# A change to a kernel

A Trainium2 kernel in raw Bass. Each change is traced through the code before it is run; then its result is given, and at the end why.

## The inputs

The reference program's inputs, by name, type and shape:

~~~text
x: float32 [2, 1024, 256]
ctx_768: float32 [2, 154, 192]
L0_attn_Wq: float32 [256, 256]
L0_attn_bq: float32 [256]
L0_attn_Wk: float32 [256, 256]
L0_attn_bk: float32 [256]
L0_attn_Wv: float32 [256, 256]
L0_attn_bv: float32 [256]
L0_attn_Wf: float32 [256, 256]
L0_attn_bf: float32 [256]
L0_xattn_Wq: float32 [256, 256]
L0_xattn_bq: float32 [256]
L0_xattn_Wk: float32 [192, 256]
L0_xattn_bk: float32 [256]
L0_xattn_Wv: float32 [192, 256]
L0_xattn_bv: float32 [256]
L0_xattn_Wo: float32 [256, 256]
L0_xattn_bo: float32 [256]
L0_ffn_router_w: float32 [256, 8]
L0_ffn_w1: float32 [8, 256, 704]
L0_ffn_v1: float32 [8, 256, 704]
L0_ffn_w2: float32 [8, 704, 256]
L0_ffn_bias: float32 [256]
L1_attn_W_qkv: float32 [256, 768]
L1_attn_b_qkv: float32 [768]
L1_attn_W_out: float32 [256, 256]
L1_attn_b_out: float32 [256]
L1_xattn_wq: float32 [256, 256]
L1_xattn_bq: float32 [256]
L1_xattn_wk: float32 [192, 256]
L1_xattn_bk: float32 [256]
L1_xattn_wv: float32 [192, 256]
L1_xattn_bv: float32 [256]
L1_xattn_wo: float32 [256, 256]
L1_xattn_bo: float32 [256]
L1_ffn_g1: float32 [256]
L1_ffn_Wq: float32 [256, 256]
L1_ffn_Wdkv: float32 [256, 128]
L1_ffn_Wuk: float32 [128, 256]
L1_ffn_Wuv: float32 [128, 256]
L1_ffn_Wo: float32 [256, 256]
L1_ffn_g2: float32 [256]
L1_ffn_gate_w: float32 [256, 8]
L1_ffn_w1: float32 [8, 256, 512]
L1_ffn_w2: float32 [8, 512, 256]
~~~

## The kernel

This version passes the check below. Parts that the changes do not touch are left out, as marked.

~~~python
from contextlib import ExitStack
import numpy as np
import concourse.bass as bass
from concourse import mybir
F32 = mybir.dt.float32
BF16 = mybir.dt.bfloat16
I32 = mybir.dt.int32
U32 = mybir.dt.uint32
ACT = mybir.ActivationFunctionType
ALU = mybir.AluOpType
AX = mybir.AxisListType
ds = bass.ds
P = 128
NB, S, D = 2, 1024, 256
# ... lines 15 to 33 left out
NPLACE = 4
def wait(eng, sem, value, start=0):
    if isinstance(value, int) and value <= 0:
        return
    eng.wait_ge(sem, start + value)
def hold(eng, sem, value, marker):
    eng.wait_ge(sem, value)
    eng.sem_inc(marker, 1)
def attention_steps(mode, keys):
    steps = []
    for qh in range(2):
        blocks = range(-(-keys // P))
        if mode == "bwd":
            blocks = [b for b in reversed(blocks) if b >= 4 * qh]
        elif mode in ("fwd", "causal"):
            blocks = [b for b in blocks if b < 4 * qh + 4]
        blocks = list(blocks)
        for kb in blocks:
            c0, c1, diag = 0, 512, None
            d = kb - 4 * qh
            if mode in ("fwd", "causal") and d >= 0:
                c0, diag = d * P, d * P
            if mode == "bwd" and d < 4:
# ... lines 57 to 77 stand in the diff
        for kind, left in kinds.items():
            if left:
                eng, us, lag, needs = tasks[kind, left[0]]
                needs = [x for x in needs if x in tasks]
                if all(x in end for x in needs):
                    start = max([free.get(eng, 0.0)] + [end[x] for x in needs])
                    ready.append((start, eng, (kind, left[0])))
        first = min(ready)
        near = [x for x in ready if x[1] == first[1] and x[0] <= first[0] + 0.1]
        start, eng, key = max(near, key=lambda x: tail_of(x[2]))
        _, us, lag, _ = tasks[key]
        free[eng] = start + us
        end[key] = start + us + lag
        order.setdefault(eng, []).append(key)
        kinds[key[0]].pop(0)
    return order, max(free.values())
class SelfAttention:
# ... lines 95 to 130 left out
    def plan(self):
        score = [sum(0.03 + max(0.05, w / 2400) + (0.06 if diag is not None else 0) for _ in range(HG))
# ... lines 133 to 244 left out
class CrossAttention:
    LEAD = 8.0
    def __init__(self, name, clip, q_scr, n):
# ... lines 248 to 252 left out
        kinds = ("F", "S") if clip else ("S",)
        self.parts = [(kind, n) for n in range(self.tiles) for kind in kinds]
# ... lines 255 to 363 left out
def build_decoder(nc, a, out):
    stack = ExitStack()
    with stack:
        words = 52900
        arena = stack.enter_context(nc.sbuf_tensor("arena", [P, words], F32))
# ... lines 369 to 371 left out
        def sem(name):
            if name not in sems:
                sems[name] = stack.enter_context(nc.semaphore(name))
            return sems[name]
        top = [0]
        def take(n):
            top[0] += n
            assert top[0] <= words, top[0]
            return arena[:, top[0] - n:top[0]]
        x_tok = take(NT * D).rearrange("p (t d) -> p t d", t=NT)
        ident = take(P)
        identb = take(P // 2).bitcast(BF16)
        mask_right = take(P // 2).bitcast(BF16)
        mask_left = take(P // 2).bitcast(BF16)
        lower = take(P // 2).bitcast(BF16)
        onesb = take(P // 2).bitcast(BF16)
# ... lines 388 to 393 stand in the diff
        tile_expert = take(NTILE).bitcast(I32)
        tile_no = take(NTILE)
        wslots = [take(2576) for _ in range(2)]
        tok_base = top[0]
        o_tok = take(NT * D)
        ats_base = top[0]
        ats = take(TPB * D).rearrange("p (t d) -> p t d", t=TPB)
        att = take(TPB * D).rearrange("p (t c q) -> p t c q", t=TPB, c=DC)
        w2_low = arena[:, tok_base:top[0]]
        r_tok = take(TPB * D).rearrange("p (t d) -> p t d", t=TPB)
        xts_flat = take(DC * S)
# ... lines 405 to 448 left out
        places = w2_high[:, 0:NPLACE * 768].bitcast(BF16).rearrange("p (s k t) -> p s k t", s=NPLACE, k=3)
        rest = arena[:, rest_base:rest_base + NPLACE * 512].rearrange("p (s t) -> p s t", s=NPLACE)
# ... lines 451 to 467 left out
        stage_done = sem("stage_done")
# ... lines 469 to 496 left out
        def load_weights(sp, n):
            if n < len(wdefs):
                for dst, src in wdefs[n]:
                    sp.dma_start(dst, src, allow_slow_non_contiguous=True).then_inc(sem(f"weights{n}"), 16)
        def weights_ready(eng, n):
            eng.wait_ge(sem(f"weights{n}"), 16 * len(wdefs[n]))
        def setup_pool(pool):
            c0 = sem("const_base")
# ... lines 505 to 509 left out
            nc.gpsimd.memset(eps_col, 1e-5)
# ... lines 511 to 531 left out
        def setup_sp(sp):
            load_weights(sp, 0)
        stages.append(("setup", {"pool": setup_pool, "sp": setup_sp}))
        def load_queries(sp, at, g):
            s, i = at.groups[g]
            row = 0
            for n, _ in PARTS:
                sp.dma_start(q_all[s][row:row + 16 * n, i].rearrange("r c h t -> r c (h t)"),
                             at.q_scr[s, i // NB, i % NB].rearrange("c (r h) t -> r c (h t)", h=HG)[0:16 * n])\
                    .then_inc(sem(f"att_ld{g}"), 16)
                row += 16 * n
        def load_group(sp, at, g):
            s, i = at.groups[g]
            q, k = stk[g % 3]
            done = sem(f"att_ld{g % 3}")
# ... lines 547 to 555 left out
                        .then_inc(done, 16)
                row += 16 * n
            if at.alibi:
                sp.dma_start(q[STK:STK + 6].rearrange("r c h t -> r c (h t)"), a["alibi_q"][s, i]).then_inc(done, 16)
                sp.dma_start(k[STK:STK + 6, :, :], a["alibi_k"][s, i]).then_inc(done, 16)
        def load_first(sp, at):
            if at.keys < S:
                load_queries(sp, at, 0)
            else:
                load_group(sp, at, 0)
        def token_stage(name, wn, source, norm, rms, outs, w, x_out=True, h_rows=None, final=False,
# ... lines 567 to 572 stand in the diff
            units = []
            for half in range(n_halves):
                for o in outs:
                    if o[0] in ("latent", "logits"):
                        units.append((o[0], o, None, half))
                    elif o[0] in ("qk", "klat"):
                        units += [(o[0], o, f, half) for f in range(2)]
                    elif o[0] in ("v", "vlat"):
                        units += [(o[0], o, None, p) for p in (2 * half, 2 * half + 1)]
            per = len(units) // n_halves
            qk_no = {}
# ... lines 584 to 586 left out
            nqk = len(qk_no)
            lats = {u: n for n, u in enumerate(u for u, x in enumerate(units) if x[0] == "latent")}
            n_work = 2 if has_in else 4
            def make_plan():
                tasks = {}
                def task(eng, kind, n, us, lag, *needs):
                    tasks[kind, n] = (eng, us, lag, needs)
                normed = "norm" if rms is None else "rms"
                for h in range(0 if has_in else n_halves):
                    task("SP", "xin", h, 0.5, 2.5)
                if context:
                    task("SP", "cload", 0, 4.0, 3.0, ("xin", n_halves - 1))
                for p in range(n_pairs if has_in else 0):
                    if source == "proj":
# ... lines 601 to 606 left out
                    task("DVE", "add", p, 0.75 if source == "proj" else 1.9, 0.15, ("prj", p), ("load", p),
                         (normed if not norm else "norm", p - 4), ("more", p - 4))
                    task("DVE", "moments", p, 1.25, 0.15, ("add", p), ("square", p - 4))
                    if norm:
                        if source == "proj":
# ... lines 612 to 614 left out
                        task("DVE", "norm", p, 0.85 if source == "proj" else 1.1, 0.15, ("spread", p), ("root", p))
                    if rms is not None:
# ... lines 617 to 625 left out
                    if between_sp:
# ... lines 627 to 629 left out
                for u, (kind, o, f, part) in enumerate(units):
# ... lines 631 to 634 left out
                    task("PE", "unit", u, {"klat": 0.9, "vlat": 0.9, "logits": 1.6}.get(kind, 1.75), 0.2, *needs)
# ... lines 636 to 638 left out
                    elif u in qk_no:
                        before = [v for v, n in qk_no.items() if n == qk_no[u] - NPLACE]
# ... lines 641 to 649 left out
                if context:
                    context.tasks(task)
                return list_order(tasks)
# ... lines 653 to 658 left out
            def tr_row(u):
                return x_tok[:, u, :] if rms is None else h_row(u)
            def stored(n):
                return 32 * (n // NPLACE)
            def half_end(half):
                return per * (half + 1)
            plan, plan_us = make_plan()
            def load_xt(sp, half):
                sp.dma_start(xts_all[:, :, 512 * half:512 * half + 512],
                             a["xT"][:, 512 * half:512 * half + 512].rearrange("(c p) t -> p c t", p=P))\
                    .then_inc(t(f"xt_in{half}"), 16)
            def store_unit(sp, u):
                kind, o, f, half = units[u]
                n = qk_no[u]
                sp.wait_ge(t("third"), n + 1)
                for j in range(2):
# ... lines 675 to 681 stand in the diff
                for k in range(2):
                    sp.dma_start(gathered[:, k, ring(p), :],
                                 y_rows[1 + k * T + 256 * p:1 + k * T + 256 * p + 256, :]
                                 .rearrange("(t p) d -> p t d", p=P)).then_inc(t(f"rows{p % 4}"), 16)
            def store_rows(sp, p):
                rows = x_tok if rms is None else h_rows
                sp.wait_ge(t("xs" if rms is None else "h"), 2 * p + 2)
                sp.dma_start(x_rows[256 * p:256 * p + 256, :].rearrange("(t p) d -> p t d", p=P), rows[:, tiles(p), :])\
                    .then_inc(sem(f"{name}_rows_out"), 16)
            def store_out(sp, p):
                sp.wait_ge(t("xs"), 2 * p + 2)
# ... lines 693 to 699 stand in the diff
                for kind, n in plan.get("SP", []):
                    if kind == "xin":
# ... lines 702 to 717 stand in the diff
                    elif kind == "cstore":
# ... lines 719 to 728 stand in the diff
                pool.wait_ge(t("second"), n + 1)
                nc.gpsimd.tensor_tensor(places[:, s, 2, :], rest[:, s, :], places[:, s, 1, :],
                                        ALU.subtract).then_inc(t("third"), 1)
            def pool_norm(pool, p):
                hold(pool, t("mv"), 2 * p + 2, t("held_pool"))
                nc.gpsimd.tensor_scalar(rstd[:, 0, ring(p)], mv[:, 0, ring(p), 1], 1e-5, None, ALU.add)\
                    .then_inc(t("pool_n"), 1)
                pool.wait_ge(t("pool_n"), 2 * p + 1)
                nc.gpsimd.tensor_tensor(rstd[:, 0, ring(p)], rstd[:, 0, ring(p)], halves[:, 0:2], ALU.pow)\
                    .then_inc(t("pool_n"), 1)
            def pool_rms(pool, p):
# ... lines 740 to 756 left out
            def pool_prog(pool):
                for kind, n in plan.get("POOL", []):
# ... lines 759 to 766 left out
                    elif kind == "cthird":
                        context.pool_third(pool, n)
# ... lines 769 to 776 left out
            def act_att(act, p):
                act.wait_ge(t("tra_ps"), p + 1)
                wait(act, t("prj_ps"), p - 3)
                nc.scalar.activation(att[:, ring(p), :, :].rearrange("p t c q -> p (t c q)"),
                                     bank[p % 2][:, :], ACT.Copy).then_inc(t("att"), 1)
            def act_root(act, p):
                act.wait_ge(t("mv"), 2 * p + 2)
                nc.scalar.activation(rstd[:, 0, ring(p)], mv[:, 0, ring(p), 1], ACT.Sqrt,
                                     bias=eps_col[:, 0:1]).then_inc(t("root"), 1)
            def act_xts(act, p):
                act.wait_ge(t("trx_ps"), p + 1)
                if p >= 4:
                    act.wait_ge(t("work_ps"), half_end(p // 2 - 2))
                at0 = 256 * (p % 4)
                nc.scalar.activation(xts[:, :, at0:at0 + 256].rearrange("p c (t q) -> p c t q", t=2),
                                     bank[4 + p % 2][:, :].rearrange("p (t c q) -> p t c q", t=2, c=DC)
                                     .rearrange("p t c q -> p c t q"), ACT.Copy).then_inc(t("xts"), 1)
            def act_first(act, u):
                kind, o, f, half = units[u]
# ... lines 796 to 802 stand in the diff
                else:
                    nc.scalar.activation(places[:, s, 0, :], work_bank(u)[:, :], ACT.Copy).then_inc(t("first"), 1)
            def act_second(act, u):
                n = qk_no[u]
                s = n % NPLACE
                act.wait_ge(t("rest_u"), n + 1)
                nc.scalar.activation(places[:, s, 1, :], rest[:, s, :], ACT.Copy).then_inc(t("second"), 1)
            def act_latent(act, u):
                half = units[u][3]
                act.wait_ge(t("work_ps"), u + 1)
                if half >= 2:
# ... lines 814 to 819 stand in the diff
                    if kind == "rows":
                        stage_rows(act, n)
                    elif kind == "att":
                        act_att(act, n)
                    elif kind == "root":
                        act_root(act, n)
                    elif kind == "xts":
                        act_xts(act, n)
                    elif kind == "latent":
                        act_latent(act, n)
                    elif kind == "first":
# ... lines 831 to 833 left out
                    elif kind == "cfirst":
                        context.act_first(act, n)
                    elif kind == "csecond":
                        context.act_second(act, n)
            def pe_tra(pe, p):
                pe.wait_ge(t("ats"), p + 1)
                wait(pe, t("att"), p - 1)
# ... lines 841 to 845 left out
            def pe_prj(pe, p):
                pe.wait_ge(t("att"), p + 1)
                wait(pe, t("r"), p - 1)
# ... lines 849 to 853 left out
            def pe_trx(pe, p):
                pe.wait_ge(t("xs" if rms is None else "h"), 2 * p + 2)
                wait(pe, t("xts"), p - 1)
# ... lines 857 to 863 left out
            def pe_unit(pe, u):
# ... lines 865 to 867 left out
                if u % per == 0:
                    if has_in:
# ... lines 870 to 872 left out
                wait(pe, t("work_free"), u + 1 - n_work)
                xt = xts[:, :, half % 2 * 512:half % 2 * 512 + 512] if has_in else \
# ... lines 875 to 900 left out
            def pe_prog(pe):
                weights_ready(pe, wn)
                for kind, n in plan.get("PE", []):
# ... lines 904 to 911 left out
                    elif kind == "ckey":
                        context.pe_keys(pe, n)
                    elif kind == "cvalue":
                        context.pe_values(pe, n)
            def dve_add(dve, p):
# ... lines 917 to 921 left out
                if source == "proj":
# ... lines 923 to 944 left out
            def dve_norm(dve, p):
                if source == "comb":
# ... lines 947 to 963 left out
            def dve_unit(dve, u):
                kind, o, f, half = units[u]
                ps = work_bank(u)
                if kind == "latent":
                    dve.wait_ge(t("lat"), lats[u] + 1)
                    dve.wait_ge(t("work_free"), u)
                    dve.sem_inc(t("work_free"), 1)
                elif kind in ("qk", "klat"):
                    n = qk_no[u]
                    s = n % NPLACE
                    dve.wait_ge(t("work_ps"), u + 1)
                    dve.wait_ge(t("first"), n + 1)
                    wait(dve, t("third"), n + 1 - NPLACE)
                    bias = o[2] if kind == "qk" else None
                    if bias is None:
                        nc.vector.tensor_tensor(rest[:, s, :], ps[:, :], places[:, s, 0, :], ALU.subtract)\
                            .then_inc(t("rest_u"), 1)
                    else:
                        nc.vector.scalar_tensor_tensor(out=rest[:, s, :], in0=ps[:, :], scalar=bias[:, f:f + 1],
                                                       in1=places[:, s, 0, :], op0=ALU.add, op1=ALU.subtract)\
                            .then_inc(t("rest_u"), 1)
                    dve.wait_ge(t("rest_u"), n + 1)
                    dve.sem_inc(t("work_free"), 1)
# ... lines 987 to 1002 left out
            def dve_prog(dve):
                if wn is not None:
                    weights_ready(dve, wn)
                for kind, n in plan.get("DVE", []):
# ... lines 1007 to 1014 left out
                        dve_norm(dve, n)
                    elif kind == "again":
                        dve_moments(dve, n, 1, [x_tok[:, u, :] for u in (2 * n, 2 * n + 1)], t("xs"), 2 * n + 2, "mv2")
                    elif kind == "rms":
                        dve_rms(dve, n)
                    elif kind == "evict":
                        dve_unit(dve, n)
                    elif kind == "cclear":
                        context.dve_clear(dve)
                    elif kind == "cbias":
                        context.dve_bias(dve, n)
                    elif kind == "crest":
# ... lines 1027 to 1033 stand in the diff
        def load_context_rows(sp):
            ct = ats.rearrange("p t d -> p (t d)")[:, 0:2 * NB * SC].rearrange("p (c t) -> p c t", c=2)
            for c, n in enumerate((P, CW - P)):
                sp.dma_start(ct[0:n, c, :], a["ctxT"][c * P:c * P + n, :]).then_inc(sem("ctx_in"), 16)
        class ContextPart:
            def __init__(self, wn):
                self.wn = wn
                self.ct = ats.rearrange("p t d -> p (t d)")[:, 0:2 * NB * SC].rearrange("p (c t) -> p c t", c=2)
                self.vx = o_tok.rearrange("p (l g b n w) -> p l g b n w", l=2, g=4, b=NB, n=2)
                self.rows = (P, CW - P)
                self.n_tok = NB * SC
                self.kunits = [(l, f) for l in range(2) for f in range(2)]
                self.vunits = [(l, b, kb) for l in range(2) for b in range(NB) for kb in range(2)]
            def t(self, n):
                return sem(f"ctx_{n}")
            def tasks(self, task):
# ... lines 1050 to 1061 left out
            def load(self, sp):
                load_context_rows(sp)
                load_weights(sp, self.wn)
                sp.dma_start(x_tok, a["x"].rearrange("b (t p) d -> p (b t) d", p=P)).then_inc(sem("x_loaded"), 16)
            def store(self, sp, n):
                t, (l, f) = self.t, self.kunits[n]
                sp.wait_ge(t("third"), n + 1)
                for j in range(2):
                    for b in range(NB):
                        sp.dma_start(kx_scr[l][f, :, j * NB + b, :].rearrange("(k r) t -> r k t", k=3),
                                     parts[j * 64:j * 64 + 64, n % 2, :, b * SC:b * SC + SC])\
                            .then_inc(t(f"scr{n % 2}"), 16)
            def store_values(self, sp):
                t = self.t
                sp.wait_ge(t("v"), len(self.vunits))
                sp.wait_ge(t("columns"), 1 + HG)
# ... lines 1078 to 1083 stand in the diff
            def pe_keys(self, pe, n):
                t, ct, (l, f) = self.t, self.ct, self.kunits[n]
                if n == 0:
                    weights_ready(pe, self.wn)
                    pe.wait_ge(t("in"), 32)
                wait(pe, t("u"), n - 1)
                for c in range(2):
                    last = nc.tensor.matmul(bank[n % 2][:, 0:self.n_tok],
                                            w_ctx[l]["wk"][0:self.rows[c], c, f * P:f * P + P],
                                            ct[0:self.rows[c], c, :], start=(c == 0), stop=(c == 1))
                last.then_inc(t("k_ps"), 1)
            def pe_values(self, pe, n):
                t, ct, (l, b, kb) = self.t, self.ct, self.vunits[n]
                wait(pe, t("v"), n - 1)
# ... lines 1098 to 1110 left out
            def act_first(self, act, n):
                t, s = self.t, n % 2
                act.wait_ge(t("u"), n + 1)
                wait(act, t(f"scr{s}"), (n // 2) * 64)
# ... lines 1115 to 1136 left out
            def dve_bias(self, dve, n):
                t, s, (l, f) = self.t, n % 2, self.kunits[n]
                if n == 0:
                    weights_ready(dve, self.wn)
                wait(dve, t("third"), n - 1)
# ... lines 1142 to 1149 left out
            def dve_values(self, dve, n):
# ... lines 1151 to 1153 left out
                if kb == 0:
                    for g in range(4):
                        last = nc.vector.tensor_tensor(
                            vx[:, l, g, b, 0, :].rearrange("p (h w) -> p h w", h=HG)[:, :, 0:HD],
                            bank[2 + n % 2][:, 64 * g:64 * g + 64].rearrange("p (h w) -> p h w", h=HG),
                            bv[:, g], ALU.add)
                else:
                    for h in range(HG):
                        r0, r1 = 32 * h, 32 * h + FEW
                        last = nc.vector.tensor_tensor(
                            vx[r0:r1, l, :, b, 1, r0:r0 + HD],
                            bank[2 + n % 2][r0:r1, 0:64].rearrange("p (g w) -> p g w", g=4),
                            bv[r0:r1, :, h], ALU.add)
                last.then_inc(t("v"), 1)
        def add_bias(pool, n, row):
            weights_ready(pool, n)
            pool.wait_ge(sem("x_loaded"), 16)
            for p in range(0, NT, 4):
                nc.gpsimd.tensor_tensor(x_tok[:, p:p + 4, :], x_tok[:, p:p + 4, :],
                                        row.unsqueeze(1).to_broadcast([P, 4, D]), ALU.add)\
                    .then_inc(sem("bias_added"), 1)
        def load_context(sp, n):
            done = sem(f"context{n}")
            sp.dma_start(v_cross.rearrange("p g b n w -> p (g b n w)"), vx_scr[n]).then_inc(done, 16)
            for s in range(2):
                row = 0
                for n_parts, part in PARTS:
                    for r in range(n_parts):
                        sp.dma_start(k_all[s][row:row + 16, :, :, 0:SC].rearrange("p h i t -> p (h i) t"),
                                     kx_scr[n][s].rearrange("(r h) i t -> r (h i) t", h=HG)
                                     [16 * part:16 * part + 16]).then_inc(done, 16)
                        row += 16
                sp.dma_start(k_all[s][STK:STK + 3, :, :, 0:SC].rearrange("p h i t -> p (h i) t"),
                             a["ones_x"].rearrange("p i (h t) -> p (i h) t", t=SC)).then_inc(done, 16)
        def context_loaded(eng, n):
            eng.wait_ge(sem(f"context{n}"), 16 * 15)
        def self_attention_stage(at, bias=None, extra_sp=None):
            def t(n):
                return sem(f"att_{n}")
# ... lines 1193 to 1208 left out
            def sp_prog(sp):
# ... lines 1210 to 1236 left out
            def pool_prog(pool):
# ... lines 1238 to 1243 left out
                for j in range(4):
                    pool_split(pool, j)
                    if j == 0 and bias:
                        add_bias(pool, *bias)
# ... lines 1248 to 1252 left out
            def pe_max(pe, j, n):
# ... lines 1254 to 1262 left out
                wait(pe, t("taken"), turn - 1)
                dst = region(turn)
                dcol = {"fwd": width - P, "causal": width - P, "bwd": 0}.get(mode)
                pitch = {4: max(P, width if width in (P, 2 * P) else P), 2: 512, 1: 1024}[len(heads)]
                for n_h, h in enumerate(heads):
                    base = n_h * pitch
                    for lo in range(0, width, 512):
                        hi = min(width, lo + 512)
                        masked = on_pe and dcol is not None and lo <= dcol < hi
# ... lines 1272 to 1277 left out
            def pe_scores(pe, k, n):
# ... lines 1279 to 1288 left out
                wait(pe, t("p"), no - 2)
                width = c1 - c0
                for n_h, h in enumerate(heads):
                    b = bank[st_bank[no % 3]]
                    at0 = n_h * width
                    last = nc.tensor.matmul(b[:, at0:at0 + width], kk[0:rows, h, kb * P:kb * P + P],
                                            q[0:rows, qh, h, c0:c1], start=True, stop=diag is None)
                    if diag is not None:
# ... lines 1297 to 1300 left out
            def pe_values(pe, k):
                j, kb, c0, c1, diag, first, end = at.steps[k]
                g, qh = at.jobs[j]
                if first:
                    if qh == 0:
                        pe.wait_ge(t("vs"), g + 1)
                    wait(pe, t("o_sb"), j)
# ... lines 1308 to 1316 left out
            def pe_move_out(pe, j):
                turn = at.turn["OT", j]
                pe.wait_ge(t("o_sb"), j + 1)
                wait(pe, t("taken"), turn - 1)
# ... lines 1321 to 1323 left out
            def pe_prog(pe):
# ... lines 1325 to 1336 left out
            def act_prog(act):
                for k, (j, kb, c0, c1, diag, first, end) in enumerate(at.steps):
                    wait(act, t("pv"), k - 3)
# ... lines 1340 to 1347 left out
            def dve_max(dve, j, n):
# ... lines 1349 to 1352 left out
                if at.adds(j, n):
# ... lines 1354 to 1357 left out
                    wait(dve, t("taken"), turn - 1)
# ... lines 1359 to 1375 left out
            def dve_move_max(dve, j):
                turn = at.turn["MT", j]
                dve.wait_ge(t("a_ps"), turn + 1)
                wait(dve, t("m_parts"), j - 1)
                nc.vector.tensor_scalar(m_f2[j % 2][0:32, :], region(turn)[0:32, 0:P], -1.0, None, ALU.mult)\
                    .then_inc(t("taken"), 1)
            def pool_split(pool, j):
                m, parts = m_f2[j % 2], m_parts2[j % 2]
                pool.wait_ge(t("taken"), at.turn["MT", j] + 1)
                wait(pool, t(f"mld{j % 2}"), 48 * (j // 2))
# ... lines 1386 to 1409 left out
            def dve_prog(dve):
# ... lines 1411 to 1421 left out
            stages.append((at.name, {"sp": sp_prog, "pool": pool_prog, "pe": pe_prog, "act": act_prog, "dve": dve_prog}))
        def cross_attention_stage(at, bias=None):
            def t(n):
                return sem(f"att_{n}")
# ... lines 1426 to 1435 left out
            def place(j, n):
# ... lines 1437 to 1444 left out
            def sp_prog(sp):
# ... lines 1446 to 1453 left out
            def pool_split(pool, j):
# ... lines 1455 to 1463 left out
                wait(pool, t(f"mld{j % 2}"), 48 * (j // 2))
# ... lines 1465 to 1473 left out
            def pool_prog(pool):
# ... lines 1475 to 1477 left out
                for j in range(len(at.jobs)):
                    pool_split(pool, j)
                    if j == 1 and bias:
                        add_bias(pool, *bias)
            def pe_max(pe, j, n):
# ... lines 1483 to 1487 left out
                wait(pe, t("taken"), turn - 1)
# ... lines 1489 to 1492 left out
            def pe_scores(pe, j, n):
# ... lines 1494 to 1501 left out
                wait(pe, t("p"), no - 2)
# ... lines 1503 to 1512 left out
            def pe_values(pe, j, tail):
                g, qh = at.jobs[j]
                s, i = at.groups[g]
                values = v_cross[:, 2 * s + i // NB, i % NB, tail, :]
                if not tail:
                    wait(pe, t("o_sb"), j)
                if at.clip:
                    pe.wait_ge(t("clip"), j * at.tiles + HG + tail)
                else:
                    pe.wait_ge(t("p"), at.part(j, "S", HG - 1 + tail) + 1)
                if tail:
                    last = nc.tensor.matmul(bank[o_bank][:, :], values, place(j, HG), start=False, stop=True)
                else:
                    for h in range(HG):
                        last = nc.tensor.matmul(bank[o_bank][32 * h:32 * h + 32, :], values[:, 32 * h:32 * h + 32],
                                                place(j, h), start=True, stop=False)
# ... lines 1529 to 1533 left out
            def pe_move_out(pe, j):
                turn = at.turn["OT", j]
                pe.wait_ge(t("o_sb"), j + 1)
                wait(pe, t("taken"), turn - 1)
# ... lines 1538 to 1540 left out
            def pe_prog(pe):
# ... lines 1542 to 1554 left out
            def act_exp(act, j, n):
# ... lines 1556 to 1559 left out
                if kind == "F":
                    no_f = j * at.tiles + tile
                    wait(act, t("clip"), no_f - nf + 1)
                    nc.scalar.activation(floors[no_f % nf], src, ACT.Exp, bias=minus_clamp[:, 0:1], scale=QSCALE)\
                        .then_inc(t("p"), 1)
                else:
                    if tile == 0:
                        wait(act, t("pv"), 2 * (j - 2))
                    nc.scalar.activation(place(j, tile), src, ACT.Exp, scale=QSCALE).then_inc(t("p"), 1)
            def act_prog(act):
# ... lines 1570 to 1581 left out
            def dve_move_max(dve, j):
                turn = at.turn["MT", j]
                dve.wait_ge(t("a_ps"), turn + 1)
                wait(dve, t("m_parts"), j - 1)
# ... lines 1586 to 1591 left out
            def dve_clip(dve, j, n):
                dve.wait_ge(t("p"), at.part(j, "S", n) + 1)
                nc.vector.scalar_tensor_tensor(out=place(j, n), in0=place(j, n), scalar=1.0,
# ... lines 1595 to 1608 left out
            def dve_prog(dve):
# ... lines 1610 to 1620 left out
            stages.append((at.name, {"sp": sp_prog, "pool": pool_prog, "pe": pe_prog, "act": act_prog, "dve": dve_prog}))
        scratch = arena[:, route_base:route_base + 20 * NT * NX]
        def routing_stage(name, soft_all, before, experts, extra_sp=None):
            def t(n):
                return sem(f"route_{n}")
# ... lines 1626 to 1658 left out
            def dve_prog(dve):
# ... lines 1660 to 1665 left out
                for src, m, oh in ((lg, m1, oh1), (lg2, m2, oh2)):
# ... lines 1667 to 1671 left out
                    if oh is oh1:
# ... lines 1673 to 1739 left out
            def pe_prog(pe):
# ... lines 1741 to 1751 left out
            def act_prog(act):
# ... lines 1753 to 1755 left out
            def pool_prog(pool):
                nc.gpsimd.iota(count_i, pattern=[[1, P]], base=0, channel_multiplier=0)
                nc.gpsimd.iota(kt_i, pattern=[[1, 2 * NT]], base=0, channel_multiplier=0)
                nc.gpsimd.iota(spare_i, pattern=[[P, NTILE]], base=1 + 2 * T, channel_multiplier=1)
                nc.gpsimd.iota(lane_i, pattern=[[1, 1]], base=1, channel_multiplier=1).then_inc(t("iota"), 1)
                pool.wait_ge(t("iota"), 1)
                nc.gpsimd.tensor_copy(count_b, count_i).then_inc(t("counts"), 1)
                nc.gpsimd.tensor_copy(kt_f, kt_i).then_inc(t("counts"), 1)
                nc.gpsimd.tensor_copy(spare, spare_i).then_inc(t("counts"), 1)
                nc.gpsimd.tensor_copy(lane_f, lane_i).then_inc(t("counts"), 1)
                pool.wait_ge(sem(f"{before}_rows_out"), 16 * NT // 2)
# ... lines 1767 to 1773 stand in the diff
        def fetch_rows(name, n):
            nc.gpsimd.indirect_dma_start(
                out=fetched[:, n % 2, :], out_offset=None, in_=x_rows,
                in_offset=bass.IndirectOffsetOnAxis(ap=row_ids[:, 0, n:n + 1].bitcast(U32), axis=0))\
                .then_inc(sem(f"{name}_in{n % 2}"), 16)
        def expert_stage(name, gated, F, wu, w2, weights_wait, bias=None, extra_sp=None):
            def t(n):
                return sem(f"experts_{n}")
            nf = (F + P - 1) // P
            fw = [min(P, F - n * P) for n in range(nf)]
            half = F // 2 if F > 512 else F
# ... lines 1785 to 1795 left out
            def t_in(s):
                return sem(f"{name}_in{s}")
            def t_out(s):
                return sem(f"{name}_out{s}")
# ... lines 1800 to 1804 left out
            def release(pool, n):
                pool.wait_ge(t_out(n % 2), 16 * (n // 2 + 1))
                pool.sem_inc(t(f"free{n % 2}"), 1)
            def pool_prog(pool):
                for s in range(2):
                    pool.sem_inc(t(f"free{s}"), 1)
                for n in range(NTILE):
                    if n >= 4:
                        release(pool, n - 4)
                    if n + 2 < NTILE:
                        pool.wait_ge(t("xT_ps"), n + 1)
                        fetch_rows(name, n + 2)
                    if n >= 2:
                        scatter(pool, n - 2)
                    if bias and n == 4:
                        add_bias(pool, *bias)
                release(pool, NTILE - 4)
                scatter(pool, NTILE - 2)
                release(pool, NTILE - 3)
                scatter(pool, NTILE - 1)
            def sp_prog(sp):
                if extra_sp:
                    extra_sp(sp)
                for s in range(2):
                    sp.wait_ge(t_out(s), 16 * ((NTILE + 1 - s) // 2))
            def pe_xt(pe, n, s, n2):
                pe.wait_ge(t_in(s), 16 * (n2 + 1))
                wait(pe, t("xT"), n)
                for c in range(DC):
                    last = nc.tensor.transpose(bank[6][:, c * P:c * P + P], xin[:, s, c * P:c * P + P], ident)
                last.then_inc(t("xT_ps"), 1)
            def pe_up(pe, n, s):
                e = pe.value_load(tile_expert[0:1, ds(n, 1)], min_val=0, max_val=NX - 1)
                pe.wait_ge(t("xT"), n + 1)
                wait(pe, t("g" if gated else "h"), n)
                for w in range(2 if gated else 1):
                    if w == 1:
                        wait(pe, t("h"), n)
# ... lines 1843 to 1849 left out
            def pe_ht(pe, n):
                pe.wait_ge(t("h"), n + 1)
                wait(pe, t("hT"), n)
# ... lines 1853 to 1856 left out
            def pe_down(pe, n, s):
                e = pe.value_load(tile_expert[0:1, ds(n, 1)], min_val=0, max_val=NX - 1)
                pe.wait_ge(t("hT"), n + 1)
                wait(pe, t("y"), n, 1)
# ... lines 1861 to 1865 left out
            def pe_prog(pe):
                weights_wait(pe)
                pe.sem_inc(t("y_ps"), 1)
# ... lines 1869 to 1890 left out
            def act_xt(act, n, s):
                act.wait_ge(t("xT_ps"), n + 1)
                wait(act, t("up"), (n - 1) * up)
                nc.scalar.activation(xT[:, s, :, :].rearrange("p c q -> p (c q)"), bank[6][:, 0:D], ACT.Copy)\
                    .then_inc(t("xT"), 1)
            def act_hidden(act, n):
                act.wait_ge(t("up"), n * up + 1)
                if gated:
                    wait(act, t("h"), n)
# ... lines 1900 to 1902 left out
                else:
                    wait(act, t("hT_ps"), n)
                    nc.scalar.activation(hs, bank[0][:, 0:F], ACT.Silu).then_inc(t("h"), 1)
            def act_out(act, n, s, n2):
                act.wait_ge(t("y_ps"), 1 + n + 1)
                wait(act, t(f"free{s}"), n2, 1)
                nc.scalar.activation(yo[:, s, :], bank[7][:, 0:D], ACT.Copy).then_inc(t("y"), 1)
            def act_prog(act):
                act.sem_inc(t("y"), 1)
# ... lines 1912 to 1927 left out
            def dve_tile(dve, n, s):
                if gated:
                    dve.wait_ge(t("g"), n + 1)
                    dve.wait_ge(t("up"), n * up + 2)
                    wait(dve, t("hT_ps"), n)
# ... lines 1933 to 1936 left out
                dve.wait_ge(t("hT_ps"), n + 1)
                wait(dve, t("y_ps"), n - 1, 1)
                whole = F // P
                last = nc.vector.tensor_copy(hT[:, s, 0:whole, :].rearrange("p n q -> p (n q)"),
                                             psum[:, 2048:2048 + whole * P])
                if whole < nf:
                    last = nc.vector.tensor_copy(hT[0:fw[whole], s, whole, :],
                                                 psum[0:fw[whole], 2048 + whole * P:2048 + whole * P + P])
                last.then_inc(t("hT"), 1)
            def dve_prog(dve):
                dve_tile(dve, 0, 0)
# ... lines 1948 to 1954 stand in the diff
        v = weights(("mat", g("L0_attn_Wq")), ("mat", g("L0_attn_Wk")), ("mat", g("L0_attn_Wv")),
                    ("row", g("L0_attn_bv")), ("col", g("L0_attn_bq")), ("col", g("L0_attn_bk")))
        W["t0"] = dict(zip(("wq", "wk", "wv", "bv", "bq", "bk"), v))
        v = weights(("mat", g("L0_xattn_Wk")), ("mat", g("L0_xattn_Wv")), ("row", g("L0_xattn_bv")),
                    ("col", g("L0_xattn_bk")),
                    ("mat", g("L1_xattn_wk")), ("mat", g("L1_xattn_wv")), ("col", g("L1_xattn_bk")))
        w_ctx = [dict(zip(("wk", "wv", "bv", "bk"), v[0:4])), dict(zip(("wk", "wv", "bk"), v[4:7]))]
        bvx1 = floor_t.rearrange("p h q -> p (h q)")[:, 0:D]
        wdefs[-1].append((bvx1, g("L1_xattn_bv").partition_broadcast(P)))
        w_ctx[1]["bv"] = bvx1
        v = weights(("mat", g("L0_attn_Wf")), ("row", g("L0_attn_bf")), ("mat", g("L0_xattn_Wq")), ("col", g("L0_xattn_bq")))
# ... lines 1966 to 1989 left out
        def up_weights0(sp, first, end):
            for e in range(first, end):
                for w, src in enumerate((g("L0_ffn_w1"), g("L0_ffn_v1"))):
                    sp.dma_start(wu0[:, e, :, w, :], src[e].rearrange("(c p) f -> p c f", p=P)).then_inc(sem("up0"), 16)
            if end == NX:
                down_weights0(sp, (4, 5))
        def down_weights0(sp, chunks):
            for n in chunks:
                r = min(P, F0 - n * P)
                sp.dma_start(w2_0[n][0:r, :, :], g("L0_ffn_w2")[:, n * P:n * P + r, :].rearrange("e p d -> p e d"))\
                    .then_inc(sem("down0"), 16)
        def weights1(sp, e):
            sp.dma_start(wu1[:, e, :, 0, :], g("L1_ffn_w1")[e].rearrange("(c p) f -> p c f", p=P))\
                .then_inc(sem("up1"), 16)
            for n in range(4 if e == NX - 1 else 0):
                sp.dma_start(w2_1[n], g("L1_ffn_w2")[:, n * P:n * P + P, :].rearrange("e p d -> p e d"))\
                    .then_inc(sem("down1"), 16)
        def weights0_wait(pe):
            pe.wait_ge(sem("up0"), 16 * 2 * NX)
            pe.wait_ge(sem("down0"), 16 * 6)
        def weights1_wait(pe):
            pe.wait_ge(sem("up1"), 16 * NX)
            pe.wait_ge(sem("down1"), 16 * 4)
# ... lines 2013 to 2018 left out
        token_stage("t0", 0, "x", False, None,
                    [("qk", w["wq"], w["bq"], q_halves), ("qk", w["wk"], w["bk"], k_scr),
                     ("v", w["wv"], w["bv"])], w, following=at0, context=ContextPart(1))
        self_attention_stage(at0, (2, W["t1"]["brow"]), lambda sp: load_weights(sp, 2))
        w = W["t1"]
        token_stage("t1", 2, "proj", True, None, [("qk", w["wq"], w["bq"], q_halves)], w,
# ... lines 2025 to 2027 left out
        token_stage("t2", 3, "proj", True, None, [("logits", w["router"], logits)], w,
                    between_sp=lambda sp, p: up_weights0(sp, p, p + 1), next_weights=False)
        routing_stage("rt0", True, "t2", "ex0", lambda sp: down_weights0(sp, (0, 1, 2, 3)))
        expert_stage("ex0", True, F0, wu0, w2_0, weights0_wait, (4, W["t3"]["brow"]),
                     lambda sp: load_weights(sp, 4))
        w = W["t3"]
        token_stage("t3", 4, "comb", True, None,
# ... lines 2035 to 2038 left out
        token_stage("t4", 5, "proj", True, None, [("qk", w["wq"], w["bq"], q_halves)], w,
# ... lines 2040 to 2042 left out
        token_stage("t5", 6, "proj", True, w["g1"],
# ... lines 2044 to 2047 left out
        token_stage("t6", 7, "proj", False, w["g2"], [("logits", w["router"], logits)], w, x_out="add",
                    h_rows=v_tok.rearrange("p (t d) -> p t d", t=NT), between_sp=weights1)
        routing_stage("rt1", False, "t6", "ex1")
        expert_stage("ex1", False, F1, wu1, w2_1, weights1_wait)
        token_stage("t7", None, "comb", True, None, [], {}, x_out=False, final=True)
        family = {"t": "tok_", "c": "ctx_", "a": "att_", "x": "att_", "m": "att_", "r": "route_", "e": "experts_"}
        def run(eng, key):
            for n, (name, progs) in enumerate(stages):
                if n:
                    eng.wait_ge(stage_done, 5 * n)
                    if key == "pool":
                        kind = family.get(stages[n - 1][0][0])
                        for other, handle in sems.items():
                            if kind and other.startswith(kind):
                                eng.sem_clear(handle)
# ... lines 2063 to 2069 stand in the diff
            run(sp, "sp")
        @block.tensor
        def _(pe):
            run(pe, "pe")
        @block.scalar
        def _(act):
            run(act, "act")
        @block.vector
        def _(dve):
            run(dve, "dve")
        @block.gpsimd
# ... lines 2081 to 2130 left out
~~~

## The check

Each version is built for the chip and then run in the instruction-level simulator with its race detector on. The run must end, and the outputs must be finite and agree with the reference within bounds. A version can fail by a data race, a semaphore race, a deadlock, NaN or inf, wrong values, a read of memory that it has not written, or a refusal by the build. The simulator fills memory that was never written with NaN and refuses most reads of bytes that still belong to an earlier tile. The race detector takes semaphore waits and drains, with what follows from them, as order. Queue order serves between TensorE's matmuls and transposes, except in the row-tile case below; on another engine it does not order a compute instruction's write after an earlier compute instruction's read, whatever the distance. It also counts as data races, when nothing orders them, two engines on one PSUM bank and 32-partition quadrant, reads included; two matmuls from different row tiles of one tiling mode into one bank and quadrant; and two Pool instructions in which different Q7 cores both read or both write the same 16 partitions, the cores being counted from each operand's start partition. A wait on an engine's compute instruction covers its earlier compute instructions. Most reads of SBUF or PSUM bytes last written under another tensor's name are refused, padding included.

## Change 1, to the kernel above

~~~diff
--- before.py
+++ after.py
@@ -57,21 +57,24 @@
                 c1, diag = (d + 1) * P, d * P
             steps.append((qh, kb, min(kb * P, keys - P), c0, c1, diag, kb == blocks[0], kb == blocks[-1]))
     return steps
+def lag_of(tasks, key):
+    return tasks[key][2]
 def list_order(tasks):
     tail = {}
     def tail_of(key):
         if key not in tail:
-            tail[key] = 0.0
-            tail[key] = tasks[key][1] + tasks[key][2] + max([tail_of(x) for x in users[key]], default=0.0)
+            tail[key] = tasks[key][1] + max([lag + tail_of(x) for x, lag in users[key]], default=tasks[key][2])
         return tail[key]
     users = {key: [] for key in tasks}
+    kinds = {}
     for key, (eng, us, lag, needs) in tasks.items():
         for x in needs:
             if x in tasks:
-                users[x].append(key)
-    kinds = {}
-    for kind, n in tasks:
-        kinds.setdefault(kind, []).append(n)
+                users[x].append((key, lag_of(tasks, x)))
+        same = kinds.setdefault(key[0], [])
+        if same:
+            users[key[0], same[-1]].append((key, 0.0))
+        same.append(key[1])
     free, end, order = {}, {}, {}
     while any(kinds.values()):
         ready = []
@@ -388,6 +391,7 @@
         pick_max = take(P // 2).bitcast(BF16)
         minus_clamp = take(1)
         eps_col = take(1)
+        idle_col = take(1)
         halves = take(16)
         expert_rank = take(NT * NX).rearrange("p (t e) -> p t e", t=NT)
         gate_w = take(2 * NT).rearrange("p (k t) -> p k t", k=2)
@@ -567,6 +571,8 @@
                         early_sp=None, following=None, between_sp=None, next_weights=True, context=None):
             def t(n):
                 return sem(f"tok_{n}")
+            def out_sem(place):
+                return sem(f"{name}_out{place}")
             wo = w.get("wo")
             has_in = source != "x"
             n_pairs, n_halves = NT // 2, NT // 4
@@ -675,7 +681,7 @@
                     dst = o[-1][f, j, half // 2]
                     rows = dst[half % 2] if len(dst.shape) == 3 else dst[:, half % 2 * 512:half % 2 * 512 + 512]
                     sp.dma_start(rows.rearrange("(k r) t -> r k t", k=3),
-                                 places[j * 64:j * 64 + 64, n % NPLACE, :, :]).then_inc(t(f"scr{n % NPLACE}"), 16)
+                                 places[j * 64:j * 64 + 64, n % NPLACE, :, :]).then_inc(out_sem(n % NPLACE), 16)
             def load_rows(sp, p):
                 if p >= 4:
                     sp.wait_ge(t("r"), p - 3)
@@ -693,7 +699,7 @@
                 sp.dma_start(out[p // 4, p % 4 * 256:p % 4 * 256 + 256, :].rearrange("(t p) d -> p t d", p=P),
                              x_tok[:, tiles(p), :]).then_inc(t("out"), 16)
             def sp_prog(sp):
-                if wn is not None and has_in and next_weights:
+                if wn is not None and source == "proj" and next_weights:
                     load_weights(sp, wn + 1)
                 if early_sp:
                     early_sp(sp)
@@ -702,16 +708,19 @@
                         load_xt(sp, n)
                     elif kind == "load":
                         load_rows(sp, n)
+                        if n == 3 and wn is not None and next_weights:
+                            load_weights(sp, wn + 1)
                     elif kind == "keep":
-                        between_sp(sp, n)
                         store_rows(sp, n)
+                        if n + 1 < n_pairs:
+                            between_sp(sp, n)
                     elif kind == "final":
                         store_out(sp, n)
                     elif kind == "store":
                         store_unit(sp, n)
                     elif kind == "ahead":
                         for place in range(NPLACE):
-                            wait(sp, t(f"scr{place}"), stored(nqk // 2))
+                            wait(sp, out_sem(place), stored(nqk // 2))
                         load_first(sp, following)
                     elif kind == "cload":
                         context.load(sp)
@@ -719,10 +728,15 @@
                         context.store(sp, n)
                 if final:
                     sp.wait_ge(t("out"), 16 * n_pairs)
-                for place in range(NPLACE if nqk else 0):
-                    sp.wait_ge(t(f"scr{place}"), stored(nqk))
                 if context:
                     context.store_values(sp)
+            def sp_stored(sp):
+                for place in range(NPLACE if nqk else 0):
+                    sp.wait_ge(out_sem(place), stored(nqk))
+                if context:
+                    context.stored(sp)
+                if between_sp:
+                    between_sp(sp, n_pairs - 1)
             def pool_third(pool, u):
                 n = qk_no[u]
                 s = n % NPLACE
@@ -796,7 +810,7 @@
                 n = qk_no[u]
                 s = n % NPLACE
                 act.wait_ge(t("work_ps"), u + 1)
-                wait(act, t(f"scr{s}"), stored(n))
+                wait(act, out_sem(s), stored(n))
                 if kind == "qk" and o[2] is not None:
                     nc.scalar.activation(places[:, s, 0, :], work_bank(u)[:, :], ACT.Identity,
                                          bias=o[2][:, f:f + 1]).then_inc(t("first"), 1)
@@ -814,6 +828,8 @@
                     act.wait_ge(t("work_ps"), half_end(half - 2))
                 nc.scalar.activation(lat[:, half % 2, :], work_bank(u)[:, :], ACT.Copy).then_inc(t("lat"), 1)
             def act_prog(act):
+                if source == "comb":
+                    nc.scalar.activation(idle_col, eps_col[:, 0:1], ACT.Sqrt).then_inc(t("table"), 1)
                 if wn is not None:
                     weights_ready(act, wn)
                 for kind, n in plan.get("ACT", []):
@@ -1027,7 +1043,7 @@
                         context.dve_rest(dve, n)
                     elif kind == "cmove":
                         context.dve_values(dve, n)
-            progs = {"sp": sp_prog, "dve": dve_prog, "pool": pool_prog, "act": act_prog}
+            progs = {"sp": sp_prog, "dve": dve_prog, "pool": pool_prog, "act": act_prog, "sp_behind": sp_stored}
             if units or source == "proj":
                 progs["pe"] = pe_prog
             stages.append((name, progs))
@@ -1078,6 +1094,8 @@
                 for l in range(2):
                     sp.dma_start(vx_scr[l], self.vx[:, l].rearrange("p g b n w -> p (g b n w)"))\
                         .then_inc(t("vstored"), 16)
+            def stored(self, sp):
+                t = self.t
                 sp.wait_ge(t("vstored"), 16 * 2)
                 for s in range(2):
                     sp.wait_ge(t(f"scr{s}"), 16 * 4 * 2)
@@ -1767,7 +1785,7 @@
                 pool.wait_ge(t("x_id"), 1)
                 fetch_rows(experts, 0)
                 fetch_rows(experts, 1)
-            progs = {"dve": dve_prog, "pe": pe_prog, "act": act_prog, "pool": pool_prog}
+            progs = {"dve": dve_prog, "pe": pe_prog, "act": act_prog, "pool": pool_prog, "undrained": "pool"}
             if extra_sp:
                 progs["sp"] = extra_sp
             stages.append((name, progs))
@@ -1948,7 +1966,8 @@
                 with dve.Fori(0, (NTILE - 1) // 2) as i:
                     dve_tile(dve, 2 * i + 1, 1)
                     dve_tile(dve, 2 * i + 2, 0)
-            progs = {"sp": sp_prog, "pool": pool_prog, "pe": pe_prog, "act": act_prog, "dve": dve_prog}
+            progs = {"sp": sp_prog, "pool": pool_prog, "pe": pe_prog, "act": act_prog, "dve": dve_prog,
+                     "undrained": "pool"}
             stages.append((name, progs))
         g = a.get
         W = {}
@@ -2063,7 +2082,12 @@
                 if key in progs:
                     progs[key](eng)
                 if n + 1 < len(stages):
-                    eng.drain().then_inc(stage_done, 1)
+                    if key == progs.get("undrained"):
+                        eng.sem_inc(stage_done, 1)
+                    else:
+                        eng.drain().then_inc(stage_done, 1)
+                if f"{key}_behind" in progs:
+                    progs[f"{key}_behind"](eng)
         block = stack.enter_context(nc.Block())
         @block.sync
         def _(sp):
~~~

### Trace

1. The hunks in diff order.
 - `list_order`: tail weights change, and each task gains a zero-lag edge to the next of its kind. Only plan order moves.
 - `idle_col = take(1)`: one word more in the arena.
 - `out_sem(place)`: names `t0_out0` and so on. It replaces `tok_scr{place}` in `store_unit`, "ahead" and `act_first`.
 - `sp_prog`: for "comb" the next weights load after `load_rows` 3. `store_rows` now precedes `between_sp`, and the last `between_sp` moves away.
 - `sp_stored`: the final waits, `context.stored` and `between_sp(sp, n_pairs - 1)` run after SP's `stage_done` increment.
 - `act_prog`: a Sqrt into `idle_col` at the head of "comb" stages.
 - Routing and expert stages: `"undrained": "pool"`, a plain `sem_inc` in place of the Pool drain.
 - `run`: handles both new keys.

2. Can the new edges make `tail_of` recurse for ever? An edge runs from (kind, previous) to (kind, next). The scheduler does `kinds[key[0]].pop(0)` in that same order, so every earlier complete schedule already respected these edges. A cycle would have left `ready` empty before the change. `users[key[0], same[-1]]` is a key of `users`, since `same` holds the second key fields. `users[x]` now holds pairs, and its only reader unpacks pairs. Depth is bounded by the task path of one stage. No cycle arises.

3. Can the new order deadlock the engines? A task becomes ready only when all of its `needs` are in `end`, so each queue is a slice of one topological order. This holds as long as the needs match the waits. Example: `store_unit` waits `third >= n + 1`, and `act_first` for n = 4 waits for place 0 at 32, which is the two DMAs of store 0. Several `needs` lines are left out, so agreement is not fully checkable, but nothing printed contradicts it.

4. `out_sem` counts. Each store gives two increments of 16, so `stored(n) = 32 * (n // 4)` holds. In t0, two qk outputs, two f and four halves make nqk = 16. Place 0 serves n = 0, 4, 8, 12 and ends at 128 = `stored(16)`. "ahead" waits for `stored(8)` = 64 per place. Could store 8 help to meet that 64 early? Store 8 needs `third >= 9`, hence `act_first` n = 8, which waited for place 0 at 64. So every increment of stores 0 and 4 landed first. The Trainium skill's page on DMA warns that two DMAs in flight on one semaphore confuse intermediate values; here only the full sum of both is used. Closed.

5. Is a semaphore cleared while `sp_stored` waits on it? In stage n + 1 Pool clears names starting with `tok_` after t0. `t0_out0` does not start with `tok_`. `ctx_vstored` and `ctx_scr0` start with `ctx_`, and the preceding name "t0" maps to `tok_`. With the old `tok_scr` names, waits behind `stage_done` would have raced the clear; the rename closes that. Expert names are `ex0_out0`, so nothing collides. Because `out_sem` is never cleared it must be fresh per stage, and `name` differs per token stage. The number of semaphores rises by four for each storing stage after the first, against the 256 on the core, of which some are reserved; the total cannot be formed from the printed lines.

6. Does the next stage read DRAM scratch too early? `k_scr` loads for at0 are issued by SP after `sp_stored`, since both run in `run(sp, "sp")`. The group 0 load by "ahead" is issued behind the `stored(nqk // 2)` wait, as before. `load_context` also runs on an SP program after `context.stored` has waited for `vstored` 32 and `scr` 128. These reads are ordered.

7. SBUF sources of the late stores: `places` in `w2_high`, `vx` on `o_tok`, and the context `parts`. Could at0 overwrite them while SP still waits? Work fed by group 0 can start before SP goes on, since group 0 was loaded in t0. Whether early PE, ACT, DVE or Pool work of at0 writes those regions depends on lines left out (buffer views and the head of Pool's program). `add_bias` writes `x_tok`, which no late store reads. This place remains possible but unshown.

8. The last `between_sp`. For t2, p = 7 calls `up_weights0(sp, 7, 8)`, and `down_weights0(sp, (4, 5))` follows when `end == NX`. `up0` reaches 16·2·NX and `down0` gets its six with the routing stage's four chunks. For t6, e = 7 adds `up1` and four `down1`. The experts wait for these sums in `weights0_wait` and `weights1_wait`. Issue moves later, past `store_rows`, so no earlier reader of the destinations loses protection. Previously these DMAs were not awaited before the stage end either, so overlap with routing is not new. Closed.

9. Weights on "comb". t3 has wn = 4: `load_weights(sp, 5)` now follows `load_rows` 3 and is still issued once, in front of t4's `weights_ready(pe, wn)`. t7 has wn None and the guard stops it. Could a "proj" stage reach "load" and issue twice? `load_rows` gathers `y_rows`, the experts' output, while `dve_add` weighs "proj" by `prj`. The task lines are left out, but a need that names no task is dropped. No double load is shown.

10. The Sqrt. Input `eps_col` is written by Pool's memset in setup, with drains and `stage_done` between. Output `idle_col` is [P, 1] fp32 in SBUF and nobody reads it. The writes in t3 and t7 are stages apart. `tok_table` is incremented and never waited on; ACT's drain precedes Pool's clear. The default bias is already used by the `Silu` call. Legal and ordered.

11. Undrained Pool in routing. The iotas are awaited by `pool.wait_ge(t("iota"), 1)`. The four copies increment `route_counts`; their waiters are in left-out lines, and those engines drain. Then the two fetches complete on `ex0_in`, awaited by `pe_xt`. Does Pool's clear of `route_` come too early? It comes after 5·n of `stage_done`, thus after the drained waiters.

12. Undrained Pool in experts. The scatters are covered by SP: `sp.wait_ge(t_out(s), 16 * ((NTILE + 1 - s) // 2))` stands before SP's drain, so t3's gather of `y_rows` is ordered. `add_bias` at n == 4 writes `x_tok` with the engine itself, and t3's DVE then updates `x_tok`. The Trainium skill's page on PSUM says a sequencer increment is no completion signal, so `sem_inc(stage_done)` alone would not cover it. Two things may: scatters 3 onward are issued on Pool after the add and awaited by SP, and a wait on an engine's compute instruction covers its earlier compute instructions; also `bias_added` exists outside every cleared family, though no waiter for it is printed. Under the check's order rule the scatter path closes this, provided that a DMA issued by Pool counts as its instruction.

13. `stage_done` itself: each engine adds one per stage after waiting for 5·n, so no increment of a later stage can fill the count. SP's wait for the next stage comes after its behind part, which waits only on DMAs already issued. No cycle.

14. Weighing: no certain fault is found. The riskiest new access is DVE's update of `x_tok` in t3 after Pool's undrained `add_bias`, closed by SP's `t_out` waits on later scatters. Next is at0 running beside t0's last stores, which rests on unseen buffer maps. If either fails, it fails as a data race. The forecast is a pass.

Verdict before the run: it passes the check (chance of passing: 66 in 100).

### Result

The version failed with a data race.

~~~text
RaceCondition: Single-core race (core 0)
READ(arena) without proper synchronization with prior op WRITE(arena) which is Pool instruction #276, but this READ is only synchronized with Pool instructions through #265.
Prior Instruction I-21844 :  PL TensorTensor wait:S[x_loaded]>=16 out=[dt.float32@arena_set:[[52900, 128], [1, 1024]]] in=[dt.float32@arena_set:[[52900, 128], [1, 1024]], dt.float32@arena_set+6661:[[52900, 128], [0, 4], [1, 256]]] op=AluOpType.add  update:S[bias_added]++1
Current Instruction I-18318 : DVE TensorScalarPtr wait:S[tok_rows0]>=32 out=[dt.float32@arena_set+18209:[[52900, 128], [1, 256]]] in=[dt.float32@arena_set+34225:[[52900, 128], [1, 256]], dt.float32@arena_set+4755:[[52900, 128], [1, 1]], dt.float32@arena_set:[[52900, 128], [1, 256]]] op0=AluOpType.mult reverse0=False op1=AluOpType.add reverse1=False apply_transpose=False is_tensor_scalar_addr=False is_scalar_tensor_tensor=True is_tensor_tensor_scan=False negate_second_output=False  update:S[tok_first_row]++1
~~~

## Trying a fix

The message names Pool's first `add_bias` write, #276, at arena offset 0, which is `x_tok`. DVE's read of the same 256 words in t3, waiting for `tok_rows0` at 32, is ordered only behind Pool's #265. Step 12 named this pair but closed it wrongly. The add is issued at n == 4 of ex0 and updates only `bias_added`. SP's waits on `t_out` show that the later scatters landed; the message shows that they do not carry the add's completion. The line `"undrained": "pool"` in the expert stage then replaces the drain by `eng.sem_inc(stage_done, 1)`, a sequencer increment. The repair tried here shows the add complete before that increment. The total in `bias_added` rests on left-out calls, so a drain behind the add with its own count serves. Routing's copies have `route_counts`, with waiters likely in left-out lines.

~~~diff
--- before.py
+++ after.py
@@ -1837,8 +1837,11 @@
                     if bias and n == 4:
                         add_bias(pool, *bias)
+                        pool.drain().then_inc(t("bias_done"), 1)
                 release(pool, NTILE - 4)
                 scatter(pool, NTILE - 2)
                 release(pool, NTILE - 3)
                 scatter(pool, NTILE - 1)
+                if bias:
+                    pool.wait_ge(t("bias_done"), 1)
             def sp_prog(sp):
                 if extra_sp:
~~~

The drain covers all the adds, and Pool's wait for its count stands before `sem_inc(stage_done, 1)`, so t3's DVE inherits the order. The end of the stage stays undrained. `experts_bias_done` is raised once, in ex0, and Pool clears it only after its own wait. No cycle arises, since the drain waits on issued work only. One semaphore more is needed, with the total unseen. Hidden faults in the routing stage or the late stores remain the larger risk. Chance of passing: 77 in 100.

The patched version passed the check.

The run confirms that, with the drain and the wait for `bias_done`, the check finds no fault; it was not run on a chip. The patch cures the fault: the adds are complete before the `stage_done` increment. It gives up some of Pool's overlap behind the add, at `n == 4`, while the end of the stage stays undrained. A wait on `bias_added` in t3's DVE program would be another place; it was not run, and its total rests on left-out calls. Drain and wait were not tested apart.

## Why change 1 failed

The rule that decides the case is the one that step 12 cites: a sequencer increment with no drain or wait for the work before it is no completion signal. The message names the pair that it leaves unordered. In the kernel before the change, `eng.drain().then_inc(stage_done, 1)` protected these lines, since the drain waited for the adds before the increment.

On a chip, many later tiles and Q7-written descriptors follow the adds, so stale data is unlikely. Not run; unclear.

The trace in hindsight. Step 12 had the right rule, then closed the place with "scatters 3 onward are issued on Pool after the add and awaited by SP". It assumed that a DMA's completion counts as completion of earlier Pool compute. The check's sentence speaks of a wait on an engine's instruction, while a scatter's `t_out` increment comes from the DMA. The Trainium skill's GPSIMD page adds that consecutive Pool instructions are no barrier between Q7 cores, and that a pair of cores generates the descriptors.

Step 12 also leaned on an unseen waiter for `bias_added`; the message shows that none orders this pair. Step 14 repeated the closure.

Step 7's open question about t0's late stores concerns lines that the patched version keeps; the check raised nothing there. Step 4's counts (16, 64, 128) and step 8's sums hold.

To carry over. When a drain before a stage signal becomes a bare `sem_inc`, list every compute instruction of that engine in the stage whose bytes any engine, that one included, uses afterwards, reads that are later overwritten included, and those in the PSUM bank and Pool partition pairs that the check names; leave out pairs of TensorE's matmuls and transposes, except in the row-tile case. For each, find a wait on its own completion or on that of a later compute instruction of the same engine, or an explicit drain of that engine behind it. A later DMA from the same Pool queue, even when awaited, does not stand in for it.
